# A change to a kernel

A Trainium2 kernel in raw Bass. Each change is traced through the code before it is run; then its result is given, and at the end why.

## The inputs

The reference program's inputs, by name, type and shape:

~~~text
x: float32 [4, 512, 512]
ctx_1024: float32 [4, 512, 256]
mask_BxS2_bf1: bool [4, 512]
L0_xattn_Wq: float32 [128, 256]
L0_xattn_bq: float32 [128]
L0_xattn_Wk: float32 [128, 256]
L0_xattn_bk: float32 [128]
L0_ffn_gate_w: float32 [8, 512]
L0_ffn_expert_fc1: float32 [8, 352, 512]
L0_ffn_expert_fc2: float32 [8, 352, 512]
L0_ffn_expert_proj: float32 [8, 512, 352]
L0_ffn_shared_fc1: float32 [1408, 512]
L0_ffn_shared_fc2: float32 [1408, 512]
L0_ffn_shared_proj: float32 [512, 1408]
L0_ffn_shared_gate_w: float32 [1, 512]
L1_xattn_Wq: float32 [512, 2048]
L1_xattn_Wk: float32 [256, 1024]
L1_xattn_Wv: float32 [256, 1024]
L1_xattn_Wo: float32 [2048, 512]
L1_ffn_SU_ug: float32 [512]
L1_ffn_SU_dp: float32 [2048]
L1_ffn_Wscale_ug: float32 [4096]
L1_ffn_Wscale_dp: float32 [512]
L1_ffn_W_up: float32 [2048, 512]
L1_ffn_W_gate: float32 [2048, 512]
L1_ffn_W_down: float32 [512, 2048]
~~~

## The kernel

This version passes the check below. Parts that the changes do not touch are left out, as marked.

~~~python
from contextlib import ExitStack
import numpy as np
import concourse.bass as bass
from concourse import mybir
F32 = mybir.dt.float32
F32R = mybir.dt.float32r
U8 = mybir.dt.uint8
I32 = mybir.dt.int32
ALU = mybir.AluOpType
ACT = mybir.ActivationFunctionType
AX = mybir.AxisListType
P = 128
B, S, C = 4, 512, 512
CV = 256
TOK = B * S
NT = TOK // P
TT = S // P
KC = C // P
KV = CV // P
D = 128
E, F_MOE, F_SHARED = 8, 352, 1408
RG = E + 2
GROUPS, HPG = 8, 2
EARLY_KEYS = GROUPS // 2
INTER = 2048
NF = INTER // P
EPS = 1e-5
# ... lines 28 to 36 stand in the diff
GROUP = 4
class Chain:
    def __init__(self, eng, sem, n=0):
        self.eng, self.sem, self.n = eng, sem, n
    def link(self, ins):
        ins.then_inc(self.sem, 1)
        self.n += 1
        self.eng.wait_ge(self.sem, self.n)
# ... lines 45 to 48 left out
        self.n, self.bank = n, bank
def f32(ap):
    return ap.bitcast(F32)
# ... lines 52 to 69 left out
def ln_buffers(sb, sem, xn, R=None, xT=None):
    R = R or ln_stat_buffers(sb, sem)
    R.xTh, R.xTl = xT or [sb(f"xT_{n}", [P, KC, TOK], F32R) for n in ("hi", "lo")]
# ... lines 73 to 86 left out
        last = pool.tensor_tensor(R.rstd[:, t], R.veps[:, t], R.mhalf[:], ALU.pow)
# ... lines 88 to 94 left out
def ln_vector(dve, R, x, dst, bank, stored=None):
# ... lines 96 to 117 left out
def ln_tensor(pe, R, ident, bank):
    def turn(t):
        pe.wait_ge(R.xn_ready, t + 1)
        for k in range(KC):
            last = pe.transpose(bank(t)[:, k * P:(k + 1) * P], R.xn[t % len(R.xn)][:, k * P:(k + 1) * P], ident)
        last.then_inc(R.xn_turned, 1)
# ... lines 124 to 129 left out
def program(nc, io):
# ... lines 131 to 137 left out
    with ExitStack() as top:
        x = top.enter_context(nc.sbuf_tensor("x", [P, NT, C], F32))
        ident = top.enter_context(nc.sbuf_tensor("ident", [P, P], F32))
        G = Bag()
        G.x, G.ident, G.ident_t = x, ident[:], ident
        sb, _, sem = scope(nc, top, "moe")
        G.moe_ln = ln_stat_buffers(sb, sem)
        G.had_dram, G.fold_dram = had_dram, fold_dram
        G.xn_dram, G.y_dram, G.k_dram, G.v_dram = xn_dram, y_dram, k_dram, v_dram
        with ExitStack() as moe:
            sb, _, sem = scope(nc, moe, "route")
            G.weights = sb("weights", [P, 3 * WSLICE], F32)
# ... lines 150 to 155 left out
            G.ctx_loaded = [sem(f"ctx_loaded{i}") for i in range(2)]
            G.ctx_hi = sem("ctx_hi")
            G.ctx_ready = sem("ctx_ready")
            G.wkv_hi = sem("wkv_hi")
            G.y_stored = [sem(f"y_stored{u}") for u in range(SUBS)]
            G.slot_token = sb("slot_token", [P, BLOCKS], I32)
            G.pos = [sb(f"slot{k}", [P, NT], I32) for k in range(2)]
            G.weight = [sb(f"weight{k}", [P, NT], F32) for k in range(2)]
            G.tile_expert = sb("tile_expert", [P, TILES], I32)
            with ExitStack() as early:
                shared_buffers(nc, early, G)
# ... lines 167 to 172 left out
            G.first_lo = sb("first_lo", [P, KC * SLOTS], F32R)
# ... lines 174 to 179 left out
    def sb(n, shape, dt):
        return ctx.enter_context(nc.sbuf_tensor(f"{name}_{n}", shape, dt))
# ... lines 182 to 187 left out
    sb, _, sem = scope(nc, ctx, "moe")
    G.x0h, G.x0l = (sb(f"xT_first_{n}", [P, KC, S], F32R) for n in ("hi", "lo"))
    G.w01h, G.w01l = (sb(f"w_first_{n}", [P, 2 * WSLICE], F32R) for n in ("hi", "lo"))
    ln_buffers(sb, sem, [G.rows[:, i * C:(i + 1) * C] for i in range(2 * SUBS)], G.moe_ln, (None, None))
    G.w_hi, G.w_ready = sem("w_hi"), sem("w_ready")
    G.raw_loaded = [sem(f"raw_loaded{j}") for j in range(GROUP)]
    G.xn_stored = [sem(f"xn_stored{i}") for i in range(2 * SUBS)]
# ... lines 195 to 217 left out
def channel_attention(nc, io, G):
# ... lines 219 to 228 left out
    with ExitStack() as ctx:
        sb, ps, sem = scope(nc, ctx, "ca")
        first_sem = sem("first")
# ... lines 232 to 270 left out
        M = Bag()
        M.wk_loaded = sem("wk_loaded")
        M.wk_hi = sem("wk_hi")
        M.wk_ready = sem("wk_ready")
        M.key_done = sem("key_done")
        M.key_out = sem("key_out")
        M.ident_loaded = sem("ident_loaded")
        M.small_loaded = sem("small_loaded")
        M.const_loaded = sem("const_loaded")
        M.w_hi = sem("w_hi")
        M.w_ready = sem("w_ready")
        M.ctx_hi = sem("ctx_hi")
        M.ctx_ready = sem("ctx_ready")
        M.had_ready = sem("had_ready")
        M.qk_done = sem("qk_done")
        M.qk_hi = sem("qk_hi")
        M.qk_ready = sem("qk_ready")
        M.s_done = sem("s_done")
        M.max_ready = sem("max_ready")
        M.exp_done = sem("exp_done")
        M.norm_ready = sem("norm_ready")
        M.a_turned = sem("a_turned")
        M.a_hi = sem("a_hi")
        M.a_ready = sem("a_ready")
        M.x_done = sem("x_done")
        M.x_added = sem("x_added")
        M.chain = sem("chain")
        M.wd_scaled = sem("wd_scaled")
        M.wd_hi = sem("wd_hi")
        M.wd_ready = sem("wd_ready")
        M.wd_done = sem("wd_done")
        M.wd_out = sem("wd_out")
        G.used_sems = range(first_sem.num, M.wd_out.num + 1)
# ... lines 304 to 315 left out
        with nc.Block() as block:
# ... lines 317 to 569 left out
            def _(pe):
# ... lines 571 to 604 left out
                def turn(i):
                    pe.wait_ge(M.norm_ready, i + 1)
                    if i >= 1:
                        pe.wait_ge(M.a_ready, i)
                    for k in range(TT):
                        last = pe.transpose(psA[:, k * P:(k + 1) * P], prob[i % NPROB][:, k * P:(k + 1) * P], ident)
                    last.then_inc(M.a_turned, 1)
# ... lines 612 to 667 left out
def shared_expert(nc, io, G):
    NG, GC, LAST = 3, GROUP, 3
    XN = 2 * SUBS
    STEPS = B * GC
    COUNT_STEP, MARK_STEPS, FILL_STEPS = 7, (1, 4), (3, 6)
    LINKS = 2
    with ExitStack() as ctx:
        sb, ps, sem = scope(nc, ctx, "moe")
        x, ident = G.x, G.ident
        raw = [G.weights[:, j * WSLICE:(j + 1) * WSLICE] for j in range(3)] + [sb("w_raw3", [P, WSLICE], F32)]
        xn = G.moe_ln.xn
        whi, wlo = ([first_slice(w01, j) for j in range(2)] + [sb(f"w_{n}{j}", [P, WSLICE], F32R) for j in range(2, GC)]
# ... lines 680 to 683 left out
        psG = [ps(f"ps_gate{i}") for i in range(2)]
# ... lines 685 to 687 left out
        R.xTh, R.xTl = (sb(f"xT_{n}", [P, KC, TOK - S], F32R) for n in ("hi", "lo"))
        PAIRS, EARLY = NT // 2, 2
        M = Bag()
        M.w_hi, M.w_ready, raw_loaded, xn_stored = G.w_hi, G.w_ready, G.raw_loaded, G.xn_stored
        M.gate_done = sem("gate_done")
        M.up_done = sem("up_done")
        M.silu_done = sem("silu_done")
        M.hidden_steps = sem("hidden_steps")
        M.hidden_ready = sem("hidden_ready")
        M.hidden_free = sem("hidden_free")
        M.y_added = sem("y_added")
        M.const_loaded = sem("const_loaded")
        M.stored = sem("stored")
        M.prep = sem("prep")
        M.prep_pool = sem("prep_pool")
        M.prep_pe = sem("prep_pe")
        M.prep_act = sem("prep_act")
        M.fold_loaded = sem("fold_loaded")
        M.fold_stored = sem("fold_stored")
# ... lines 707 to 718 left out
        sc1 = sb("row_scratch", [P, NT], F32)
# ... lines 720 to 723 left out
        first = [sb(f"is_entry{k}", [P, NT, E], F32) for k in range(2)]
# ... lines 725 to 727 left out
        load = sb("expert_load", [P, E], F32)
# ... lines 729 to 741 left out
        high_f = sb("slot_high_f", [P, NT], F32)
        pos, weight = G.pos, G.weight
        counts = sb("counts", [P, P + NT], I32)
        counts_f = counts[:].bitcast(F32)
        upto, token = counts_f[:, 0:P], counts_f[:, P:]
        HEAD = WSLICE // P
        at_low = [whi[3][:].rearrange("p (t l) -> p t l", t=HEAD),
                  wlo[3][:, 0:(NT - HEAD) * P].rearrange("p (t l) -> p t l", t=NT - HEAD)]
        token_at = wlo[3][:, (NT - HEAD) * P:(NT - HEAD) * P + NT * BLOCKS].rearrange("p (t h) -> p t h", t=NT)
        table = sb("table_part", [P, BLOCKS], F32)
        M.routed = sem("routed")
        M.counted = sem("counted")
        M.route_chain = sem("route_chain")
        M.counts_ready = sem("counts_ready")
        M.hot_ready = sem("hot_ready")
        M.table_summed = sem("table_summed")
        M.table_taken = sem("table_taken")
# ... lines 759 to 771 left out
        def groups(eng, body):
# ... lines 773 to 775 left out
        with nc.Block() as block:
            @block.sync
            def _(sp):
# ... lines 779 to 789 left out
                        load_chunk(g, j)
                refill(1, GC)
# ... lines 792 to 798 stand in the diff
                pool.iota(counts[:, 0:P], pattern=[[1, P]], base=0, channel_multiplier=0).then_inc(M.counts_ready, 1)
                pool.iota(counts[:, P:], pattern=[[P, NT]], base=0, channel_multiplier=1).then_inc(M.counts_ready, 1)
# ... lines 801 to 804 left out
                for k in range(C // FOLD):
# ... lines 806 to 810 left out
                    for st in range(4):
                        src = fold[st % 2][:].rearrange("p (a two b) c -> p a two (b c)", two=2, b=1 << st)
                        dst = fold[1 - st % 2][:].rearrange("p (a two b) c -> p a two (b c)", two=2, b=1 << st)
                        pool.tensor_tensor(dst[:, :, 0, :], src[:, :, 0, :], src[:, :, 1, :], ALU.add).then_inc(M.prep_pool, 1)
                        ch.n += 1
                        ch.link(pool.tensor_tensor(dst[:, :, 1, :], src[:, :, 0, :], src[:, :, 1, :], ALU.subtract))
                    pool.dma_start(fold_v[:, :, c], fold[0][:]).then_inc(M.fold_stored, 16)
                pool.wait_ge(M.fold_stored, 16 * (C // FOLD))
# ... lines 819 to 826 stand in the diff
                    split_shared_hi(act, G, j, raw[j], whi[j], g + 1)
                high = ln_scalar(act, R, ln_dst, ln_bank)
# ... lines 829 to 832 left out
                act.activation(grh, gr[:], ACT.Copy).then_inc(M.prep_act, 1)
                act.activation(sums_r[:], sums[:], ACT.Copy).then_inc(M.prep_act, 1)
                def gates(b):
                    t = slice(TT * b, TT * b + TT)
                    act.wait_ge(M.prep_pe, 2 * b + 2)
                    act.activation(lg[:, t, :], psU[0][:, 0:TT * RG].rearrange("p (t e) -> p t e", t=TT), ACT.Copy).then_inc(M.prep_act, 1)
# ... lines 839 to 846 left out
                def body(g, gc, which):
                    for s in range(B * gc):
                        b, j = divmod(s, gc)
                        if s < gc - (GC - 2):
                            act.wait_ge(M.hidden_free, g * STEPS + s + 1)
                            split_hi(g, GC - 2 + s)
                        if b == B - 1 and j >= 2 and which != "last":
                            act.wait_ge(M.hidden_free, g * STEPS + s + 1)
                            split_hi(g + 1, j - 2)
                        act.wait_ge(M.gate_done, g * STEPS + s + 1)
                        act.wait_ge(M.hidden_ready, g * STEPS + s + 1)
                        ins = act.activation(act_out[s % 2][:], psG[s % 2][:], ACT.Silu)
                        ins.then_inc(M.silu_done, 1)
                        if which == "first":
                            if s % GC == 3:
                                gates(s // GC)
                            beside(s)
                        if which == "middle" and s == 1:
                            act.wait_ge(M.prep, 4)
                            act.activation(pr[:], pr[:], ACT.Exp).then_inc(M.prep_act, 1)
                groups(act, body)
            @block.vector
            def _(dve):
# ... lines 870 to 901 left out
                def count():
                    dve.wait_ge(M.counted, 1)
                    dve.tensor_copy(slot[:], psG[1][:, 0:NT * E].rearrange("p (t e) -> p t e", t=NT)).then_inc(M.routed, 1)
                    dve.reduce_sum(load[:], psU[1][:, 0:NT * E].rearrange("p (t e) -> p e t", t=NT),
                                   axis=AX.X).then_inc(M.routed, 1)
                    dve.wait_ge(M.routed, 3)
                def place_tiles():
# ... lines 909 to 911 left out
                    rt.link(dve.tensor_scalar(load[:], load[:], float(P - 1), None, ALU.add))
                    rt.link(dve.tensor_copy(entries[:], load[:]))
                    for n in range(2):
# ... lines 915 to 920 stand in the diff
                    rt.link(dve.tensor_scalar(start[:, 0, :], start[:, 0, :], float(BIGS), None, ALU.min))
# ... lines 922 to 927 stand in the diff
                def place_slots():
                    for n, t in enumerate((slice(0, BIGS), slice(BIGS, TILES))):
# ... lines 930 to 947 left out
                def mark_slots(k):
# ... lines 949 to 953 left out
                    rt.link(dve.tensor_copy(low_f[:], low7[:]))
                    rt.link(dve.tensor_copy(high_f[:], high[:]))
                    if k == 1:
                        dve.wait_ge(M.table_summed, 1)
                    rt.link(dve.tensor_tensor(token_at, high_f[:].unsqueeze(2).broadcast_to([P, NT, BLOCKS]),
                                              upto[:, 0:BLOCKS].unsqueeze(1).broadcast_to([P, NT, BLOCKS]),
                                              ALU.is_equal))
                    rt.link(dve.tensor_tensor(token_at, f32(token_at),
                                              token.unsqueeze(2).broadcast_to([P, NT, BLOCKS]), ALU.mult))
                def mark_rows(k):
                    for part, t in zip(at_low, (slice(0, HEAD), slice(HEAD, NT))):
                        n = t.stop - t.start
                        rt.link(dve.tensor_tensor(part, low_f[:, t].unsqueeze(2).broadcast_to([P, n, P]),
                                                  upto.unsqueeze(1).broadcast_to([P, n, P]), ALU.is_equal))
                    dve.sem_inc(M.hot_ready, 1)
                def take_table(k):
                    dve.wait_ge(M.table_summed, k + 1)
                    bank = psG[FILL_STEPS[k] % 2]
                    if k == 0:
                        dve.tensor_copy(table[:], bank[:, 0:BLOCKS]).then_inc(M.table_taken, 1)
                    else:
                        dve.wait_ge(M.table_taken, 1)
                        dve.tensor_tensor(G.slot_token[:], bank[:, 0:BLOCKS], table[:], ALU.add).then_inc(M.table_taken, 1)
                def route(s):
                    if s == 0:
                        dve.wait_ge(M.prep_act, 2 + 3 * B)
                        ch.link(dve.reduce_max(sc1[:], lg[:, :, 0:E], axis=AX.X))
                        ch.link(dve.tensor_tensor(pr[:], lg[:, :, 0:E], sc1[:].unsqueeze(2).broadcast_to([P, NT, E]), ALU.subtract))
# ... lines 982 to 1021 left out
                def body(g, gc, which):
# ... lines 1023 to 1060 left out
            def _(pe):
# ... lines 1062 to 1081 left out
                              start=True, stop=True).then_inc(M.counted, 1)
                def fill_table(k, at):
                    pe.wait_ge(M.hot_ready, k + 1)
                    pe.wait_ge(M.hidden_steps, (at + 2) * LINKS + 1)
                    for t in range(NT):
                        last = pe.matmul(psG[FILL_STEPS[k] % 2][:, 0:BLOCKS], at_low[t // HEAD][:, t % HEAD, :],
                                         token_at[:, t, :], start=t == 0, stop=t == NT - 1)
                    last.then_inc(M.table_summed, 1)
                pe.sem_inc(M.hidden_free, 2)
                def gate_up(g, gc, s, which):
                    b, j = divmod(s % (B * gc), gc)
# ... lines 1093 to 1129 left out
                def body(g, gc, which):
                    for s in range(B * gc):
                        if which == "middle" and s == COUNT_STEP + 1:
                            pe.wait_ge(M.routed, 3)
                        if which == "last" and s - 1 in FILL_STEPS:
                            pe.wait_ge(M.table_taken, FILL_STEPS.index(s - 1) + 1)
                        if not (which == "last" and s == B * gc - 1):
                            gate_up(g, gc, s + 1, which)
                        if which == "first":
                            beside(s)
                        if which == "middle" and s == COUNT_STEP:
                            count_entries(g * STEPS + s)
                        if which == "last" and s in FILL_STEPS:
                            fill_table(FILL_STEPS.index(s), g * STEPS + s)
                        down_step(g, gc, s, which)
                gate_up(0, GC, 0, "first")
                groups(pe, body)
class Tile:
# ... lines 1148 to 1167 stand in the diff
    down = 2 * KC * F_MOE
    sp.dma_start(raw[:, 0:down], w[:, 0:down]).then_inc(G.gate_up_loaded[t.p], 16)
    sp.dma_start(raw[:, down:], w[:, down:]).then_inc(G.down_loaded[t.p], 16)
def gather_rows(pool, G, t):
    for u in range(t.subs):
        n = t.block + u
        at = (t.p * SUBS + u) * C
        pool.indirect_dma_start(
            out=G.rows[:, at:at + C], out_offset=None, in_=G.xn_dram,
            in_offset=bass.IndirectOffsetOnAxis(ap=G.slot_token[:, n:n + 1], axis=0)).then_inc(G.rows_loaded[t.p], 16)
def sparse_experts(nc, io, G):
    GATE, UP, DOWN = 0, KC * F_MOE, 2 * KC * F_MOE
    widths = [min(P, F_MOE - f * P) for f in range(FCH)]
# ... lines 1181 to 1192 stand in the diff
        hl = sb("hidden_lo", [P, FCH, SLOTS], F32R)
        ysb = [sb(f"y{u}", [P, C], F32) for u in range(SUBS)]
# ... lines 1195 to 1199 left out
        M = Bag()
        gu_loaded, down_loaded, rows_loaded = G.gate_up_loaded, G.down_loaded, G.rows_loaded
        y_stored = G.y_stored
        M.mask_loaded = sem("mask_loaded")
        M.gu_hi = sem("gate_up_hi")
        M.gu_ready = sem("gate_up_ready")
        M.down_hi = sem("down_hi")
        M.down_ready = sem("down_ready")
        M.turned = sem("turned")
        M.x_hi = sem("x_hi")
        M.x_ready = sem("x_ready")
        M.h_done = sem("h_done")
        M.silu_done = sem("silu_done")
        M.prod_done = sem("prod_done")
        M.hT_done = sem("hidden_turned")
        M.hidden_hi = sem("hidden_hi")
        M.hidden_ready = sem("hidden_ready")
# ... lines 1217 to 1229 stand in the diff
            return slice(u * P, (u + 1) * P)
# ... lines 1231 to 1237 stand in the diff
        def small_hidden(t):
            return (last_hh, last_hl) if isinstance(t.n, int) and t.n == LAST.n else (hh[:, :, 0:P], hl[:, :, 0:P])
        ALL_SUBS = LAST.subs_before + LAST.subs
# ... lines 1241 to 1247 stand in the diff
                    for u in range(t.subs):
                        sp.wait_ge(M.y_copied, t.subs_before + SUBS + u + 1)
                        sp.dma_start(G.y_dram[bass.ds((t.block + u) * P, P), :], ysb[u][:]).then_inc(y_stored[u], 16)
                def body(t, which):
                    if not isinstance(t.n, int) or t.n + 2 < TILES:
                        sp.wait_ge(M.down_ready, t.n + 1)
                        load_expert(sp, io, G, t.after(2), raw[t.p])
                    elif t.n + 2 == TILES:
                        sp.wait_ge(M.turned, t.subs_before + t.subs)
# ... lines 1257 to 1263 stand in the diff
                    if which != "first":
                        store_y(t.after(-1))
                steps(sp, body)
# ... lines 1267 to 1273 stand in the diff
                    context_low(pool, G, b)
            @block.scalar
            def _(act):
                def split_gate_up(t):
                    act.wait_ge(gu_loaded[t.p], (t.n + 2 - t.p) * 8)
                    for a, b in ((GATE, UP), (UP, DOWN)):
                        act.activation(whi[t.p][:, a:b], raw[t.p][:, a:b], ACT.Copy).then_inc(M.gu_hi, 1)
                def split_down(t):
                    act.wait_ge(down_loaded[t.p], (t.n + 2 - t.p) * 8)
                    act.activation(whi[t.p][:, DOWN:], raw[t.p][:, DOWN:], ACT.Copy).then_inc(M.down_hi, 1)
                def turned_high(t):
                    for u in range(t.subs):
                        act.wait_ge(M.turned, t.subs_before + u + 1)
                        act.activation(xh[t.p][:, :, turned_columns(u)], psT[u][:].rearrange("p (k n) -> p k n", k=KC),
                                       ACT.Copy).then_inc(M.x_hi, 1)
                def copy_y(t, subs=None):
                    for u in subs or range(t.subs):
                        act.wait_ge(M.y_done, t.subs_before + u + 1)
                        at_least(act, y_stored[u], 16 * (t.bigs if u else t.n))
                        act.activation(ysb[u][:], psY[u][:], ACT.Copy).then_inc(M.y_copied, 1)
                def hidden_high(t):
                    act.wait_ge(M.hT_done, t.smalls + 1)
                    if t.j != LAST.j:
                        act.wait_ge(M.y_done, t.subs_before)
# ... lines 1298 to 1306 stand in the diff
                    if which != "last":
                        split_gate_up(t.after(1))
                    if t.small:
                        act.wait_ge(M.h_done, t.h_before + 1)
                        act.wait_ge(M.prod_done, t.steps_before)
                        act.activation(silu[:, 0:F_MOE], psH[0][:, 0:F_MOE], ACT.Silu).then_inc(M.silu_done, 1)
                    else:
                        for f, w in enumerate(widths):
                            act.wait_ge(M.h_done, t.h_before + f + 1)
                            if which != "first":
                                act.wait_ge(M.prod_done, t.steps_before)
                            act.activation(chunk(silu, f), psH[f][0:w, 0:SLOTS], ACT.Silu).then_inc(M.silu_done, 1)
# ... lines 1319 to 1325 left out
                    if which == "last":
                        copy_y(t.after(-1), [0])
                    if t.small:
# ... lines 1329 to 1337 stand in the diff
                copy_y(LAST)
            @block.vector
            def _(dve):
                def split_gate_up(t):
                    for n, (a, b) in enumerate(((GATE, UP), (UP, DOWN))):
                        dve.wait_ge(M.gu_hi, t.n * 2 + n + 1)
                        dve.tensor_tensor(wlo[t.p][:, a:b], raw[t.p][:, a:b], f32(whi[t.p][:, a:b]), ALU.subtract).then_inc(M.gu_ready, 1)
                def split_down(t):
                    dve.wait_ge(M.down_hi, t.n + 1)
                    dve.tensor_tensor(wlo[t.p][:, DOWN:], raw[t.p][:, DOWN:], f32(whi[t.p][:, DOWN:]), ALU.subtract).then_inc(M.down_ready, 1)
                def turned_low(t):
                    for u in range(t.subs):
                        dve.wait_ge(M.x_hi, t.subs_before + u + 1)
                        dve.tensor_tensor(xl[t.p][:, :, turned_columns(u)], psT[u][:].rearrange("p (k n) -> p k n", k=KC),
                                          f32(xh[t.p][:, :, turned_columns(u)]), ALU.subtract).then_inc(M.x_ready, 1)
                def hidden_low(t):
                    dve.wait_ge(M.hidden_hi, t.steps_before + 1)
# ... lines 1355 to 1363 stand in the diff
                    if t.small:
                        dve.wait_ge(M.silu_done, t.steps_before + 1)
                        dve.wait_ge(M.h_done, t.h_before + 2)
                        dve.wait_ge(M.hidden_ready, t.steps_before)
                        dve.tensor_tensor(prod[:, 0:F_MOE], psH[1][:, 0:F_MOE], silu[:, 0:F_MOE], ALU.mult).then_inc(M.prod_done, 1)
                    else:
                        for f, w in enumerate(widths):
                            dve.wait_ge(M.silu_done, t.steps_before + f + 1)
                            if which != "first":
                                dve.wait_ge(M.hidden_ready, t.steps_before)
                            dve.tensor_tensor(chunk(prod, f), psH[f][0:w, SLOTS:], chunk(silu, f), ALU.mult).then_inc(M.prod_done, 1)
# ... lines 1375 to 1383 left out
                    else:
                        for f, w in enumerate(widths):
                            dve.wait_ge(M.prod_done, t.steps_before + f + 1)
                            if which != "first":
                                dve.wait_ge(M.y_done, t.subs_before)
                            dve.tensor_copy(hh[0:w, f, :], chunk(prod, f)).then_inc(M.hidden_hi, 1)
                            dve.wait_ge(M.hidden_hi, t.steps_before + f + 1)
                            dve.tensor_tensor(hl[0:w, f, :], chunk(prod, f), f32(hh[0:w, f, :]), ALU.subtract).then_inc(M.hidden_ready, 1)
                    if which != "last":
# ... lines 1393 to 1399 stand in the diff
                    pe.wait_ge(rows_loaded[t.p], t.rows_upto * 16)
                    at_least(pe, M.x_ready, t.subs_before)
                    for u in range(t.subs):
                        for k in range(KC):
                            last = pe.transpose(psT[u][:, k * P:(k + 1) * P], rows[t.p][u][:, k * P:(k + 1) * P], ident)
                        last.then_inc(M.turned, 1)
                def turn_hidden(t):
                    pe.wait_ge(M.prod_done, t.steps_before + 1)
                    pe.wait_ge(M.hidden_ready, t.steps_before)
# ... lines 1409 to 1423 left out
                def gate_up(t):
# ... lines 1425 to 1433 left out
                    for f, w in enumerate(widths):
                        for o, half in ((GATE, 0), (UP, SLOTS)):
                            for k in range(KC):
                                c = slice(o + k * F_MOE + f * P, o + k * F_MOE + f * P + w)
# ... lines 1438 to 1444 stand in the diff
                    if which != "first":
                        pe.wait_ge(M.prod_done, t.steps_before)
                    gate_up(t)
                    if which != "last":
                        turn(t.after(1))
                    if which == "middle":
                        down(t.after(-1))
                    if which == "last":
                        down(t.after(-1), [0])
                    if t.small:
                        turn_hidden(t)
                    if which == "last":
# ... lines 1457 to 1471 stand in the diff
    return G.first_lo[:].rearrange("p (k n) -> p k n", k=KV)
def load_q(sp, io, G, g):
    n = KC * HPG * D
    sp.dma_start(G.weights[:, 0:n], io["xa_w"][g, :, 0:n]).then_inc(G.q_loaded, 16)
# ... lines 1476 to 1480 left out
def context_high(act, G, b):
    raw = context_buffer(G, b % 2).rearrange("p k n -> p (k n)")
    act.wait_ge(G.ctx_loaded[b % 2], 16 * (b // 2 + 1))
    act.activation(G.kvh[b % 2][:], raw, ACT.Copy).then_inc(G.ctx_hi, 1)
def context_low(pool, G, b):
    raw = context_buffer(G, b % 2).rearrange("p k n -> p (k n)")
    pool.wait_ge(G.ctx_hi, b + 1)
    pool.tensor_tensor(G.kvl[b % 2][:], raw, f32(G.kvh[b % 2][:]), ALU.subtract).then_inc(G.ctx_ready, 1)
def cross_attention(nc, io, G, L):
    UNITS = B * HPG
    TILES = UNITS * TT
# ... lines 1492 to 1494 left out
    with ExitStack() as ctx:
        sb, ps, sem = scope(nc, ctx, "xa")
        x, ident = G.x, G.ident
        NQ, NKV, NO = KC * HPG * D, 2 * KV * D, HPG * C
        NW = KV * GROUPS * D
# ... lines 1500 to 1506 stand in the diff
        STAGES = len(stage)
# ... lines 1508 to 1511 left out
        wkh, wvh = late_hi[:, 0:NK], G.wvh[:]
        wkl = late_lo[:, 0:NK]
        wvl = [first_values(G), late_lo[:, NW:NW + 2 * S].rearrange("p (k n) -> p k n", k=KV)]
# ... lines 1515 to 1534 left out
        M = Bag()
        kv_loaded = [sem(f"kv_loaded{i}") for i in range(2)]
        kv_stored = [sem(f"kv_stored{i}") for i in range(STAGES)]
        M.y_taken = sem("y_taken")
        M.y_chain = sem("y_chain")
        M.o_loaded = sem("o_loaded")
        M.wkv_ready = sem("wkv_ready")
        M.kv_done = sem("kv_done")
        M.kv_out = sem("kv_out")
        M.kv_hi = sem("kv_hi")
        M.kv_ready = sem("kv_ready")
        M.q_hi = sem("q_hi")
        M.q_ready = sem("q_ready")
        M.wo_hi = sem("wo_hi")
        M.wo_ready = sem("wo_ready")
        M.proj_done = sem("proj_done")
        M.proj_hi = sem("proj_hi")
        M.proj_ready = sem("proj_ready")
        M.s_done = sem("s_done")
        M.max_ready = sem("max_ready")
        M.exp_done = sem("exp_done")
        M.inv_ready = sem("inv_ready")
        M.norm_even = sem("norm_even")
        M.norm_odd = sem("norm_odd")
        M.p_turned = sem("p_turned")
        M.pt_hi = sem("pt_hi")
        M.pt_ready = sem("pt_ready")
        M.o_done = sem("o_done")
        M.x_added = sem("x_added")
        M.chain = sem("chain")
# ... lines 1565 to 1604 left out
        def groups(eng, body):
# ... lines 1606 to 1615 left out
        with nc.Block() as block:
            @block.sync
            def _(sp):
# ... lines 1619 to 1625 stand in the diff
                def load_kv(pair, g, b):
                    raw, done = rawkv[b % 2], kv_loaded[b % 2]
                    sp.dma_start(raw[:, 0:S], G.k_dram[bass.ds(pair, 1), :, :].rearrange("one p s -> p (one s)")).then_inc(done, 16)
                    sp.dma_start(raw[:, S:].rearrange("p (t d) -> p t d", t=TT),
                                 G.v_dram[b, :, :, bass.ds(g * D, D)].rearrange("t p d -> p t d")).then_inc(done, 16)
# ... lines 1631 to 1667 left out
            def _(pool):
# ... lines 1669 to 1687 left out
                def body(g, which):
                    for b in range(B):
                        if not (which == "last" and b == B - 1):
                            if which == "last" and b == B - 2:
                                next_rstd(0)
                                pool.wait_ge(L.const_loaded, 48)
                                row_fly(pool, L, 0)
                            kv_low(g * B + b + 1, (b + 1) % B)
# ... lines 1696 to 1700 left out
            def _(act):
# ... lines 1702 to 1729 left out
                def turned_high(i, tt):
                    act.wait_ge(M.p_turned, i + 1)
                    act.activation(PTh[:, :, tt * P:(tt + 1) * P], psT[tt % 2][:].rearrange("p (k n) -> p k n", k=TT),
                                   ACT.Copy).then_inc(M.pt_hi, 1)
# ... lines 1734 to 1772 left out
                def body(g, which):
# ... lines 1774 to 1843 left out
            def _(dve):
# ... lines 1845 to 1869 left out
                def turned_low(i, tt):
                    dve.wait_ge(M.pt_hi, i + 1)
                    dve.tensor_tensor(PTl[:, :, tt * P:(tt + 1) * P], psT[tt % 2][:].rearrange("p (k n) -> p k n", k=TT),
                                      f32(PTh[:, :, tt * P:(tt + 1) * P]), ALU.subtract).then_inc(M.pt_ready, 1)
                def add_x(pair, b, tt):
                    dve.wait_ge(M.o_done, pair * TT + tt + 1)
                    t = TT * b + tt
                    dve.tensor_tensor(x[:, t, :], psO[tt % 2][:], x[:, t, :], ALU.add).then_inc(M.x_added, 1)
                yc = Chain(dve, M.y_chain)
                def add_experts(t):
                    dve.wait_ge(y_loaded[t % RING], 32 * (t // RING + 1))
                    for k in range(2):
                        yc.link(dve.scalar_tensor_tensor(out=x[:, t, :], in0=y_rows[t % RING][k], scalar=G.weight[k][:, t:t + 1],
                                                         in1=x[:, t, :], op0=ALU.mult, op1=ALU.add))
# ... lines 1884 to 1890 stand in the diff
                stats, norm, low = ln_vector(dve, R, x, xT_tile(R), ln_bank)
                def first_softmax():
# ... lines 1893 to 1917 left out
                def body(g, which):
# ... lines 1919 to 1990 left out
            def _(pe):
# ... lines 1992 to 2033 left out
                def turn(i, n, tt):
                    pe.wait_ge(M.norm_odd if tt % 2 else M.norm_even, n + 1)
                    at_least(pe, M.pt_ready, i - 1)
                    for k in range(TT):
                        last = pe.transpose(psT[tt % 2][:, k * P:(k + 1) * P], prob[tt][:, k * P:(k + 1) * P], ident)
                    last.then_inc(M.p_turned, 1)
# ... lines 2040 to 2076 left out
                def body(g, which):
# ... lines 2078 to 2161 left out
    sb, _, sem = scope(nc, ctx, "late")
    L = Bag()
    L.xTh, L.xTl = sb("xT_hi", [P, KC, TOK], F32R), sb("xT_lo", [P, KC, TOK], F32R)
    L.wqh, L.wql = sb("wq_hi", [P, 2 * C], F32R), sb("wq_lo", [P, 2 * C], F32R)
    L.rows = sb("rows", [P, 4 * C], F32)
    L.row = [L.rows[:, i * C:(i + 1) * C] for i in range(4)]
    L.had, L.hadr = sb("h128", [P, P], F32), sb("h128_r", [P, P], F32R)
    L.tabs = sb("tables", [P, 3, NF], F32)
# ... lines 2170 to 2254 left out
def final_ffn(nc, io, G, L):
    with ExitStack() as ctx:
# ... lines 2257 to 2263 left out
        psG = [ps(f"ps_gate{i}") for i in range(2)]
# ... lines 2265 to 2294 left out
        with nc.Block() as block:
# ... lines 2296 to 2324 left out
            def _(act):
                def split_down(s):
                    act.wait_ge(L.dn_loaded[s % 3], 16 * (s // 3 + 1))
                    if s >= 3:
                        act.wait_ge(M.down_done, s - 2)
                    act.activation(dn_hi[s % 3][:], final_raw(G, s)[1], ACT.Copy).then_inc(M.dn_hi, 1)
# ... lines 2331 to 2355 left out
            def _(dve):
                def split_down(s):
                    dve.wait_ge(M.dn_hi, s + 1)
                    dve.tensor_tensor(dn_lo[s % 3][:], final_raw(G, s)[1], f32(dn_hi[s % 3][:]),
                                      ALU.subtract).then_inc(M.dn_ready, 1)
# ... lines 2361 to 2512 left out
~~~

## The check

Each version is built for the chip and then run in the instruction-level simulator with its race detector on. The run must end, and the outputs must be finite and agree with the reference within bounds. A version can fail by a data race, a semaphore race, a deadlock, NaN or inf, wrong values, a read of memory that it has not written, or a refusal by the build. The simulator fills memory that was never written with NaN and refuses most reads of bytes that still belong to an earlier tile.

## Change 1, to the kernel above

~~~diff
--- before.py
+++ after.py
@@ -28,9 +28,9 @@
 MASKED = 3.0e38
 SLOTS = 256
 SUBS = SLOTS // P
-BIGS, SMALLS = 2 * TOK // SLOTS, E
+BIGS, SMALLS = 2 * TOK // SLOTS, E - 1
 TILES = BIGS + SMALLS
-BLOCKS = SUBS * BIGS + SMALLS
+BLOCKS = SUBS * BIGS + SMALLS + SMALLS % 2
 FCH = -(-F_MOE // P)
 EW = 2 * KC * F_MOE + FCH * C
 WSLICE = 3 * C
@@ -792,7 +792,7 @@
                 refill(NG - 1, LAST)
                 sp.wait_ge(M.table_taken, 2)
                 sp.wait_ge(M.w_ready, ((NG - 1) * GC + LAST) * 3)
-                load_expert(sp, io, G, Tile(0), G.weights[:, 0:EW])
+                load_expert(sp, io, G, FIRST_TILE, G.weights[:, 0:EW])
             @block.gpsimd
             def _(pool):
                 rstd = ln_gpsimd(pool, R, None)
@@ -819,8 +819,8 @@
                 pool.wait_ge(M.table_taken, 2)
                 for i in range(XN):
                     pool.wait_ge(xn_stored[i], 16 * (NT // XN))
-                for j in range(2):
-                    gather_rows(pool, G, Tile(j))
+                for t in (FIRST_TILE, FIRST_TILE.after(1)):
+                    gather_rows(pool, G, t)
             @block.scalar
             def _(act):
                 def split_hi(g, j):
@@ -915,6 +915,12 @@
                         rt.link(dve.tensor_scalar(halved[:, n, :], entries[:], P.bit_length() - n, None, ALU.logical_shift_right))
                     rt.link(dve.tensor_copy(nblock[:], halved[:]))
                     big, small = nblock[:, 0, :], nblock[:, 1, :]
+                    odd, odds = load, sc1[:, 0:1]
+                    rt.link(dve.scalar_tensor_tensor(out=odd[:], in0=big, scalar=-float(SUBS), in1=small,
+                                                     op0=ALU.mult, op1=ALU.add))
+                    rt.link(dve.reduce_sum(odds, odd[:], axis=AX.X))
+                    rt.link(dve.tensor_scalar(odds, odds, SMALLS + 0.5, None, ALU.is_gt))
+                    rt.link(dve.tensor_tensor(big[:, E - 1:E], big[:, E - 1:E], odds, ALU.add))
                     before(start[:, 0, :], big)
                     rt.link(dve.tensor_tensor(end[:, 0, :], start[:, 0, :], big, ALU.add))
                     rt.link(dve.tensor_scalar(end[:, 0, :], end[:, 0, :], float(BIGS), None, ALU.min))
@@ -922,6 +928,7 @@
                     rt.link(dve.tensor_tensor(whole[:], end[:, 0, :], start[:, 0, :], ALU.subtract))
                     rt.link(dve.scalar_tensor_tensor(out=small, in0=whole[:], scalar=-float(SUBS), in1=small,
                                                      op0=ALU.mult, op1=ALU.add))
+                    rt.link(dve.tensor_scalar(small, small, 0.0, None, ALU.max))
                     before(start[:, 1, :], small)
                     rt.link(dve.tensor_scalar(start[:, 1, :], start[:, 1, :], float(BIGS), None, ALU.add))
                     rt.link(dve.tensor_tensor(end[:, 1, :], start[:, 1, :], small, ALU.add))
@@ -1148,20 +1155,26 @@
     ROUND = 6
     def __init__(self, j, it=0):
         r, q = divmod(j, 3)
+        opening = isinstance(it, int) and it == 0 and j < 3
         self.j, self.it = j, it
-        self.small, self.p = q == 2, j % 2
+        self.n, self.p = it * 6 + j - 1, (j - 1) % 2
+        self.small = q == 2 and not opening
         self.subs = 1 if self.small else SUBS
-        self.n = it * 6 + j
-        self.subs_before = it * 10 + 5 * r + 2 * q
-        self.bigs, self.smalls = it * 4 + 2 * r + min(q, 2), it * 2 + r
         self.steps = 1 if self.small else FCH
-        self.steps_before = it * 14 + 7 * r + 3 * q
-        self.h_before = it * 16 + 8 * r + 3 * q
-        self.rows_upto = it * 5 + 5 * (j // 6) + (2, 2, 3, 4, 5, 5)[j % 6]
+        if opening:
+            self.subs_before, self.bigs, self.smalls = self.n * SUBS, self.n, 0
+            self.steps_before = self.h_before = self.n * FCH
+        else:
+            self.subs_before = it * 10 + 5 * r + 2 * q - 1
+            self.bigs, self.smalls = it * 4 + 2 * r + min(q, 2), it * 2 + r - 1
+            self.steps_before = it * 14 + 7 * r + 3 * q - 1
+            self.h_before = it * 16 + 8 * r + 3 * q - 2
+        self.rows_upto = it * 5 + 5 * (j // 6) + (1, 2, 2, 4, 4, 5)[j % 6]
         self.column = self.smalls + BIGS if self.small else self.bigs
         self.block = self.smalls + SUBS * BIGS if self.small else self.bigs * SUBS
     def after(self, d):
         return Tile(self.j + d, self.it)
+FIRST_TILE, LAST_TILE = Tile(1), Tile(TILES)
 def load_expert(sp, io, G, t, raw):
     expert = sp.value_load(G.tile_expert[0:1, bass.ds(t.column, 1)], min_val=0, max_val=E - 1)
     w = io["expert_w"][bass.ds(expert, 1), :, :].rearrange("one p n -> p (one n)")
@@ -1181,12 +1194,12 @@
     with ExitStack() as ctx:
         sb, ps, sem = scope(nc, ctx, "ex")
         ident = G.ident
-        raw = [G.weights[:, 0:EW], sb("w_raw1", [P, EW], F32)]
+        raw = [sb("w_raw1", [P, EW], F32), G.weights[:, 0:EW]][::-1]
         whi = [sb(f"w_hi{i}", [P, EW], F32R) for i in range(2)]
         wlo = [sb(f"w_lo{i}", [P, EW], F32R) for i in range(2)]
         rows = [[G.rows[:, (i * SUBS + u) * C:(i * SUBS + u + 1) * C] for u in range(SUBS)] for i in range(2)]
         xh = [sb(f"xT_hi{i}", [P, KC, SLOTS], F32R) for i in range(2)]
-        xl = [G.first_lo[:].rearrange("p (k n) -> p k n", k=KC), sb("xT_lo1", [P, KC, SLOTS], F32R)]
+        xl = [sb("xT_lo0", [P, KC, SLOTS], F32R), G.first_lo[:].rearrange("p (k n) -> p k n", k=KC)]
         silu = sb("silu", [P, FCH * SLOTS], F32)
         prod = sb("hidden", [P, FCH * SLOTS], F32)
         hh = sb("hidden_hi", [P, FCH, SLOTS], F32R)
@@ -1217,13 +1230,13 @@
         M.y_done = sem("y_done")
         M.y_copied = sem("y_copied")
         def steps(eng, body):
-            for j in range(Tile.ROUND):
-                body(Tile(j), "first" if j == 0 else "middle")
-            with eng.Fori(1, TILES // Tile.ROUND - 1) as it:
+            for j in range(1, Tile.ROUND):
+                body(Tile(j), "first" if j == 1 else "middle")
+            with eng.Fori(1, (TILES + 1) // Tile.ROUND - 1) as it:
                 for j in range(Tile.ROUND):
                     body(Tile(j, it), "middle")
-            for j in range(TILES - Tile.ROUND, TILES):
-                body(Tile(j), "last" if j == TILES - 1 else "middle")
+            for j in range(TILES + 1 - Tile.ROUND, TILES + 1):
+                body(Tile(j), "last" if j == TILES else "middle")
         def chunk(buffer, f):
             return buffer[0:widths[f], f * SLOTS:(f + 1) * SLOTS]
         def turned_columns(u):
@@ -1231,7 +1244,7 @@
         def at_least(eng, s, v):
             if not isinstance(v, int) or v > 0:
                 eng.wait_ge(s, v)
-        LAST = Tile(TILES - 1)
+        LAST = LAST_TILE
         late_hidden = xh[1 - LAST.p][:].rearrange("p k n -> p (k n)")
         last_hh, last_hl = (late_hidden[:, i * FCH * P:(i + 1) * FCH * P].rearrange("p (f n) -> p f n", f=FCH)
                             for i in range(2))
@@ -1241,7 +1254,7 @@
         with nc.Block() as block:
             @block.sync
             def _(sp):
-                load_expert(sp, io, G, Tile(1), raw[1])
+                load_expert(sp, io, G, FIRST_TILE.after(1), raw[1])
                 sp.dma_start(mask8[:], io["mask"].partition_broadcast(P)).then_inc(M.mask_loaded, 16)
                 sp.sem_clear(G.used_sems)
                 def store_y(t):
@@ -1257,7 +1270,7 @@
                         load_context(sp, io, G, 0, 0)
                         sp.wait_ge(M.gu_ready, 2 * (t.n + 1))
                         sp.wait_ge(M.down_ready, t.n + 1)
-                        load_wkv(sp, io, G)
+                        load_wkv(sp, io, raw[t.p], G)
                     else:
                         sp.wait_ge(M.turned, ALL_SUBS)
                         load_context(sp, io, G, 1, 1)
@@ -1267,7 +1280,7 @@
                 store_y(LAST)
             @block.gpsimd
             def _(pool):
-                for j in range(2, TILES):
+                for j in range(3, TILES + 1):
                     pool.wait_ge(M.turned, Tile(j - 1).subs_before)
                     gather_rows(pool, G, Tile(j))
                 for b in range(2):
@@ -1298,9 +1311,9 @@
                     act.activation(small_hidden(t)[0], psX[:, 0:FCH * P].rearrange("p (f n) -> p f n", f=FCH),
                                    ACT.Copy).then_inc(M.hidden_hi, 1)
                 act.sem_inc(M.y_copied, SUBS)
-                split_gate_up(Tile(0))
-                turned_high(Tile(0))
-                split_down(Tile(0))
+                split_gate_up(FIRST_TILE)
+                turned_high(FIRST_TILE)
+                split_down(FIRST_TILE)
                 def body(t, which):
                     if which == "middle":
                         act.wait_ge(M.h_done, t.h_before)
@@ -1329,9 +1342,9 @@
                         hidden_high(t)
                     if which == "last":
                         act.wait_ge(G.wv_loaded, 16 * KV)
-                        act.activation(value_half(G.wvh[:], 0), value_half(raw_values(G), 0), ACT.Copy).then_inc(G.wkv_hi, 1)
+                        act.activation(value_half(G.wvh[:], 0), value_half(raw_values(raw[1 - LAST.p]), 0), ACT.Copy).then_inc(G.wkv_hi, 1)
                         copy_y(t.after(-1), [1])
-                        act.activation(value_half(G.wvh[:], 1), value_half(raw_values(G), 1), ACT.Copy).then_inc(G.wkv_hi, 1)
+                        act.activation(value_half(G.wvh[:], 1), value_half(raw_values(raw[1 - LAST.p]), 1), ACT.Copy).then_inc(G.wkv_hi, 1)
                     if which != "last":
                         split_down(t.after(1))
                 steps(act, body)
@@ -1355,9 +1368,9 @@
                     hi, lo = small_hidden(t)
                     dve.tensor_tensor(lo, psX[:, 0:FCH * P].rearrange("p (f n) -> p f n", f=FCH),
                                       f32(hi), ALU.subtract).then_inc(M.hidden_ready, 1)
-                split_gate_up(Tile(0))
-                turned_low(Tile(0))
-                split_down(Tile(0))
+                split_gate_up(FIRST_TILE)
+                turned_low(FIRST_TILE)
+                split_down(FIRST_TILE)
                 def body(t, which):
                     if which != "last":
                         split_gate_up(t.after(1))
@@ -1393,7 +1406,7 @@
                         split_down(t.after(1))
                 steps(dve, body)
                 dve.wait_ge(G.wkv_hi, 1)
-                dve.tensor_tensor(first_values(G), value_half(raw_values(G), 0), f32(value_half(G.wvh[:], 0)), ALU.subtract)
+                dve.tensor_tensor(first_values(G), value_half(raw_values(raw[1 - LAST.p]), 0), f32(value_half(G.wvh[:], 0)), ALU.subtract)
             @block.tensor
             def _(pe):
                 def turn(t):
@@ -1438,7 +1451,7 @@
                                 ins = product(pe, psH[f][0:w, half:half + SLOTS], (whi[p][:, c], wlo[p][:, c]),
                                               (xh[p][:, k, :], xl[p][:, k, :]), k == 0, k == KC - 1)
                         ins.then_inc(M.h_done, 1)
-                turn(Tile(0))
+                turn(FIRST_TILE)
                 def body(t, which):
                     pe.wait_ge(M.gu_ready, t.n * 2 + 2)
                     pe.wait_ge(M.x_ready, t.subs_before + t.subs)
@@ -1457,15 +1470,15 @@
                         down(t.after(-1), [1])
                 steps(pe, body)
                 down(LAST)
-def load_wkv(sp, io, G):
+def load_wkv(sp, io, raw, G):
     q = KC * HPG * D
     for first, groups, loaded in ((KV, GROUPS, G.wv_loaded), (0, GROUPS - EARLY_KEYS, G.wk_loaded)):
         for n in range(first, first + KV):
-            sp.dma_start(G.weights[:, n * groups * D:(n + 1) * groups * D].rearrange("p (g d) -> p g d", g=groups),
+            sp.dma_start(raw[:, n * groups * D:(n + 1) * groups * D].rearrange("p (g d) -> p g d", g=groups),
                          io["xa_w"][GROUPS - groups:, :, q + n * D:q + (n + 1) * D].rearrange("g p d -> p g d")
                          ).then_inc(loaded, 16)
-def raw_values(G):
-    return G.weights[:, KV * GROUPS * D:2 * KV * GROUPS * D]
+def raw_values(raw):
+    return raw[:, KV * GROUPS * D:2 * KV * GROUPS * D]
 def value_half(w, half):
     return w.rearrange("p (k two n) -> p k two n", k=KV, two=2)[:, :, half, :]
 def first_values(G):
@@ -1500,7 +1513,7 @@
         LATE_KEYS = GROUPS - EARLY_KEYS
         NK = KV * LATE_KEYS * D
         HEAD = 2 * NW
-        rw = G.weights[:, 0:HEAD]
+        rw = f32(L.xTh[:].rearrange("p k n -> p (k n)"))[:, 0:HEAD]
         rq, ro = G.weights[:, 0:NQ], G.weights[:, 0:NO]
         prob = [G.weights[:, NQ + i * S:NQ + (i + 1) * S] for i in range(4)]
         stage = [G.weights[:, NQ + i * S:NQ + (i + 1) * S] for i in range(4, 7)] + L.row[0:2]
@@ -1619,7 +1632,6 @@
                 for b in range(2, B):
                     sp.wait_ge(G.ctx_ready, b - 1)
                     load_context(sp, io, G, b, b % 2)
-                sp.wait_ge(M.wkv_ready, 2)
                 load_q(sp, io, G, 0)
                 sp.dma_start(L.had[:], io["h128"]).then_inc(L.const_loaded, 16)
                 sp.dma_start(L.tabs[:], io["ffn_tables"]).then_inc(L.const_loaded, 16)
@@ -1884,7 +1896,7 @@
                     dve.sem_inc(M.y_taken, 1)
                 dve.sem_inc(M.wo_ready, 1)
                 dve.wait_ge(G.wkv_hi, 2)
-                dve.tensor_tensor(wvl[1], value_half(raw_values(G), 1), f32(value_half(wvh, 1)),
+                dve.tensor_tensor(wvl[1], value_half(raw_values(rw), 1), f32(value_half(wvh, 1)),
                                   ALU.subtract).then_inc(M.wkv_ready, 1)
                 dve.wait_ge(G.wkv_hi, 3)
                 dve.tensor_tensor(wkl, rw[:, 0:NK], f32(wkh), ALU.subtract).then_inc(M.wkv_ready, 1)
~~~

### Trace

1. Diff, hunk by hunk.
- Constants: SMALLS 8 to 7, TILES 24 to 23; BLOCKS = 32 + 7 + 1 = 40, unchanged.
- Shared block: first `load_expert` and both opening gathers use FIRST_TILE and its successor.
- `place_tiles`: four chained VectorE operations on `load`, `sc1[:, 0:1]` and `big`, then a clamp of `small` at 0.
- `Tile`: j starts at 1, n = 6·it + j − 1, p = (j − 1) % 2; counters rewritten; FIRST_TILE and LAST_TILE added.
- `sparse_experts`: `raw` spelled reversed, `xl` swapped, `steps` bounds moved, LAST = Tile(23), pool loop from 3 to 23.
- `load_wkv` and `raw_values` take a buffer; the target is `raw[t.p]`.
- `cross_attention`: `rw` becomes a view of `L.xTh`; the `wkv_ready` wait before `load_q` goes.

2. Does the extra big tile fit the tables? `(c+127) >> 7` is the number of 128-row blocks and `>> 8` its half rounded down, so `small - 2*big` is 0 or 1 per expert. TOK is 2048, hence 4096 entries and at most 39 blocks. Eight odd experts have an even block total of at most 38, so 15 bigs, and the increment makes 16 = BIGS. With fewer odd experts, clipping at 16 leaves at most 39 − 32 = 7 smalls. The new clamp handles −1 for the padded expert. Placement fits.

3. Are the new operands legal and ordered? All are SBUF on VectorE, `[P, E]` or `[P, 1]`. The Trainium skill's VectorE page warns that a same-engine read after write needs a semaphore; each operation is wrapped in `rt.link`, which increments and waits. `load` was copied into `entries` before reuse. Later readers of `sc1` or `load` in `place_slots` are left out. `odds` as a `tensor_scalar` input and output is in-place at equal addresses. Nothing bad is visible here.

4. Tile counters, first trips. Tile(1): n 0, p 0, subs_before 0, steps_before 0, rows_upto 2. Tile(2): n 1, p 1, subs 2, steps 3, h 3, rows 2. Tile(3): subs 5 − 1 = 4, steps 7 − 1 = 6, h 8 − 2 = 6, rows 4 on p 0. Tile(5) is small: subs 8, steps 12, h 12, smalls 0, rows 5. Tile(6): subs 9, steps 13, h 14, rows 5 + 1 = 6 on p 1 (2 + 2 + 2). All equal the running sums.

5. Middle and last trips. Tile(0, 1) matches Tile(6); its `after(-1)` is Tile(−1, 1): small, n 4, p 0, subs 10 − 5 + 4 − 1 = 8, correct. `Fori(1, 3)` gives it = 1, 2, hence j 6 to 17; the tail runs 18 to 23. Tile(23): n 22, p 0, small, smalls 6, column 22 of 23, block 38 of 40. `(t.n + 2 - t.p) * 8` gives 16 for n = 0 and 1, and 32 for n = 2. Counts close.

6. Gathers: the pool waits `Tile(j - 1).subs_before`; for j = 3 that is 2, Tile(1) turned, the last user of rows[0]. For j = 23 it is Tile(22).subs_before, so Tile(21), n = 20, p 0, has been turned. The gather for LAST then writes `rows[0][0]`, which is `G.rows[:, 0:512]`. Previously LAST had p = 1 and wrote columns 1024 to 1536.

7. `raw`: the reversed list is `[G.weights[:, 0:EW], w_raw1]`, the same order as before, so the first load into G.weights matches raw[0]. At n = 21, p = 1, `load_wkv` writes w_raw1 after `gu_ready` 44 and `down_ready` 22, when its subtractions are done. It writes columns 0 to 1024 and 2048 to 4096, inside EW = 4352. `raw[1 - LAST.p]` is raw[1], the same buffer.

8. Does `rw` name those bytes later? `L.xTh` is 8192 words, so 4096 fit. `w_raw1` is the first allocation shown in its scope and `xT_hi` the first in "late", so equal addresses are plausible; the lines that enter the late scope are left out. The removed `wkv_ready` wait guarded G.weights, where the key and value weights no longer lie; G.weights now held tile 22's weights, whose splits end in the earlier block. The removal fits.

9. `xl`: n = 22 uses xT_lo0 and n = 21 uses first_lo. `first_values(G)` is written after VectorE's last step, which followed `h_done` of LAST. This closes.

10. Does `load_context(sp, io, G, 0, 0)` still land on free bytes? At n = 21 the only wait in front of it for the buffer is `sp.wait_ge(M.turned, t.subs_before + t.subs)`. `turned` is incremented by transposes that read `rows`, so this wait frees row buffers. Batch 1 into buffer 1 waits `ALL_SUBS`, which frees LAST's rows. `context_buffer` and `load_context` are left out of the print and do not stand in the diff.

11. The context is KV·S = 1024 words (KV = 2, as `first_values` also shapes it), exactly one half of G.rows. Before the change, n = 22 had p = 0 and LAST had p = 1: buffer 0 could be taken once rows[0] was turned. If it lies in G.rows as one contiguous piece clear of LAST's old columns 1024 to 1536, it is columns 0 to 1024. After the change n = 21 has p = 1 and LAST p = 0, so the wait frees rows[1] while columns 0 to 512 belong to LAST.

12. Is anything else ordering them? `turned` for n = 21 arrives from `turn(t.after(1))` in the body of n = 20. LAST's gather is released by n = 20's turn, and PE reads rows[0] in the body of n = 21 after `gate_up`. The sync queue waits on neither `rows_loaded` for LAST nor LAST's `turned` before loading context 0. The DMA page says DMAs on different queues are not ordered without a completion wait. The context DMA then races with the gather's write and PE's read. Only a `context_buffer` that already follows the parity of TILES would escape.

13. Forecast: counters, placement and the weight move hold together. The flipped parity of the last two tiles is not carried into the printed context loads, whose waits now free the other half of the rows. A data race on G.rows columns 0 to 512 is expected first; it rests on the inferred place of the unseen buffer. The alias of `rw` is the second risk.

Verdict before the run: it fails with a data race (chance of passing: 36 in 100).

### Result

The version read memory that it had not written, or went out of bounds.

~~~text
RuntimeError: Attempt to read data for sbuf tensor late_xT_hi (id: 137) accessed memory that's potentially conflicting with
  - ex_w_raw1 (line 181, 
~~~

## Trying a fix

The read is through `late_xT_hi`; the bytes are still marked as `ex_w_raw1`, and the message is cut after its line 181. At n = 21, p = 1, `load_wkv` fills `raw[1]`, the scoped `w_raw1`; change 1 then reads these weights through `rw`, a view of `L.xTh`. Equal addresses do not make one tensor. One repair is a buffer that outlives the expert scope: G.weights as `raw[1]`. So the shared block must preload the second tile there and the expert block load the first into `raw[0]`; `rw` and the `wkv_ready` wait return. By the same parity, context 0 waits for n = 21's rows[1], while LAST uses rows[0]. That buffer's place is unprinted; a clash is likely, so both contexts wait `ALL_SUBS`.

~~~diff
--- before.py
+++ after.py
@@ -793,5 +793,5 @@
                 sp.wait_ge(M.table_taken, 2)
                 sp.wait_ge(M.w_ready, ((NG - 1) * GC + LAST) * 3)
-                load_expert(sp, io, G, FIRST_TILE, G.weights[:, 0:EW])
+                load_expert(sp, io, G, FIRST_TILE.after(1), G.weights[:, 0:EW])
             @block.gpsimd
             def _(pool):
@@ -1195,5 +1195,5 @@
         sb, ps, sem = scope(nc, ctx, "ex")
         ident = G.ident
-        raw = [sb("w_raw1", [P, EW], F32), G.weights[:, 0:EW]][::-1]
+        raw = [sb("w_raw0", [P, EW], F32), G.weights[:, 0:EW]]
         whi = [sb(f"w_hi{i}", [P, EW], F32R) for i in range(2)]
         wlo = [sb(f"w_lo{i}", [P, EW], F32R) for i in range(2)]
@@ -1255,5 +1255,5 @@
             @block.sync
             def _(sp):
-                load_expert(sp, io, G, FIRST_TILE.after(1), raw[1])
+                load_expert(sp, io, G, FIRST_TILE, raw[0])
                 sp.dma_start(mask8[:], io["mask"].partition_broadcast(P)).then_inc(M.mask_loaded, 16)
                 sp.sem_clear(G.used_sems)
@@ -1267,6 +1267,4 @@
                         load_expert(sp, io, G, t.after(2), raw[t.p])
                     elif t.n + 2 == TILES:
-                        sp.wait_ge(M.turned, t.subs_before + t.subs)
-                        load_context(sp, io, G, 0, 0)
                         sp.wait_ge(M.gu_ready, 2 * (t.n + 1))
                         sp.wait_ge(M.down_ready, t.n + 1)
@@ -1274,4 +1272,5 @@
                     else:
                         sp.wait_ge(M.turned, ALL_SUBS)
+                        load_context(sp, io, G, 0, 0)
                         load_context(sp, io, G, 1, 1)
                     if which != "first":
@@ -1514,5 +1513,5 @@
         NK = KV * LATE_KEYS * D
         HEAD = 2 * NW
-        rw = f32(L.xTh[:].rearrange("p k n -> p (k n)"))[:, 0:HEAD]
+        rw = G.weights[:, 0:HEAD]
         rq, ro = G.weights[:, 0:NQ], G.weights[:, 0:NO]
         prob = [G.weights[:, NQ + i * S:NQ + (i + 1) * S] for i in range(4)]
@@ -1633,4 +1632,5 @@
                     sp.wait_ge(G.ctx_ready, b - 1)
                     load_context(sp, io, G, b, b % 2)
+                sp.wait_ge(M.wkv_ready, 2)
                 load_q(sp, io, G, 0)
                 sp.dma_start(L.had[:], io["h128"]).then_inc(L.const_loaded, 16)
~~~

Writer and readers of the key and value weights now name G.weights, and `load_q` again waits for both subtractions. Load counts per parity stay 16 for the first two tiles, and the space total is unchanged. `ALL_SUBS` is reached by PE in the body of n = 21, so the moved context load adds no visible cycle. The left-out ScalarE and context lines, and later faults that the first one hid, are the remaining risk; passing is likelier than not. Chance of passing: 74 in 100.

The patched version passed the check.

The run confirms that the alias was the stopping fault; the patched version was not run on a chip. The patch cures it, giving up the first tile's preload and the new place of `rw`. "must preload the second tile there" is too strong: `w_raw1`, allocated in an outer scope and read under its own name, would remove the alias too, if there is room to keep it that long. Moving context 0 behind `ALL_SUBS` rests on a guess about the left-out `context_buffer`, was not tested alone, and may over-order.

## Why change 1 failed

The rule comes from the message and the stated check: the simulator refuses most reads through one SBUF tensor's name of bytes that still belong to another. Before the change, `load_wkv`, `raw_values` and `rw` all named `G.weights`, which is allocated outside the expert scope; writer and readers shared one handle and one address.

Whether a chip would be harmed is unclear. If the new view starts exactly where the loaded buffer did, and nothing else writes those bytes before the reads, the alias fetches the right bytes and only the checker objects. With any other offset it reads wrong words. The message proves an overlap, not equal starts, and the lines that enter the late scope are left out.

The trace in hindsight. Step 8 met the place and let it go: "so equal addresses are plausible". It asked where the bytes lie and not under which name they were written, although the printed code and the stated check were enough to settle that. Step 13 ranked this alias second, so the cause was only partly reached. Its claim that "counters, placement and the weight move hold together" is false for the weight move, and the data race that it and the verdict named is not the failure that the run reported.

Steps 10 to 13 built the race on G.rows columns 0 to 512 from a guessed layout of `context_buffer`. The failing run's printed message reports no race. The patched version moves that context load behind LAST's turn, so its pass neither confirms nor excludes the race: either it was there and the patch closed it, or step 12's own exception holds, or the buffer lies elsewhere than step 11 guessed. The counter arithmetic of steps 4 and 5 recounts correctly.

To carry over. When a change moves a buffer that is loaded in one scope and read in a later one, check that the reads use the tensor that was written, or a view of it, and that its allocation outlives them. Most reads of the old bytes through a new tensor at the same address are refused by this simulator, and the new tensor's offset needs its own proof.
